# A change to a kernel

A Trainium2 kernel in raw Bass. Each change is traced through the code before it is run; then its result is given, and at the end why.

## The inputs

From the reference program:

~~~python
kernel_name = 'mk_macaron_d1_jaxref_r8_c6a4de'
~~~

The reference program's inputs, by name, type and shape:

~~~text
L0_attn_x: float32 [8, 1024, 128]
L0_attn_Wq: float32 [128, 128]
L0_attn_Wk: float32 [128, 128]
L0_attn_Wv: float32 [128, 128]
L0_attn_Wo: float32 [128, 128]
L0_attn_bo: float32 [128]
L0_ffn_Wg: float32 [8, 128, 512]
L0_ffn_Wu: float32 [8, 128, 512]
L0_ffn_Wd: float32 [8, 512, 128]
~~~

## The kernel

This version passes the check below. Parts that the changes do not touch are left out, as marked.

~~~python
from collections import defaultdict
from contextlib import ExitStack
import concourse.bass as bass
from concourse import mybir
P = 128
F32 = mybir.dt.float32
F16 = mybir.dt.float16
BF16 = mybir.dt.bfloat16
I32 = mybir.dt.int32
ALU = mybir.AluOpType
ACT = mybir.ActivationFunctionType
AX = mybir.AxisListType
LN_EPS = 1e-5
ATT_EPS = 1e-5
HEADS = 16
W_EXP = 4
MIN_EXP = 40
H_EXP = 2 * (7 + W_EXP + 1) - 15
EXP_MASK = 0x7F800000
# ... lines 20 to 26 left out
def macaron_program(nc, x_d, wq_d, wk_d, wv_d, wo_d, bo_d, wg_d, wu_d, wd_d, out_d):
    B, L, E = x_d.shape
    X, _, FF = wg_d.shape
    D = E // HEADS
    T = 512
    TT = T // P
    BB = L // T
    NB = B * BB
# ... lines 35 to 52 stand in the diff
    seg_of = {fb: s for s, fb in enumerate(segs)}
    NS = len(segs)
    NU = NS * NC
    parts = [(s, CUTS[z], CUTS[z + 1]) for z in range(NZ) for s in range(2)] + [(s, 0, NC) for s in range(2, NS)]
    units = [(s, c) for s, c0, c1 in parts for c in range(c0, c1)]
    starts, ends_at, u = [], [], 0
    for s, c0, c1 in parts:
# ... lines 60 to 64 left out
    NF, N_ALL = seg_end[0], seg_end[1]
    assert B == 8 and len(seg_of) == 2 * NB
    pe_at, act_at, dve_at, pool_at, sp_at = (defaultdict(list) for _ in range(5))
    load, pair, held = defaultdict(int), {}, {}
# ... lines 69 to 106 left out
    def layer_norm(t, i, of):
# ... lines 108 to 111 left out
        for j in range(TT):
            act_at[t + j].append((of + "norm", TT * i + j))
        act_at[t + TT].append((of + "hi", i))
        t = gpsimd(t + TT + 1, of + "lo", i, 1)
        sp_at[t].append((of + "T", i))
        normed[of] = t
        return t + 1
    evacs = []
    def results(t, e):
# ... lines 121 to 127 stand in the diff
        return units.index((0, SL * x))
    for x in range(X):
        for w, lead in (("g", -6), ("u", -5), ("d", 0)):
            t = LATE.get((w, x), max(first_use(x) + lead, 0))
            if x or w == "d":
                act_at[t].append(("w" + w + "_hi", x))
                if (w, x) in VECTOR_LOW:
                    dve_at[VECTOR_LOW[w, x]].append(("w" + w + "_lo", x))
                    load[VECTOR_LOW[w, x]] += SPARE
                else:
                    pool_at[t].append(("w" + w + "_lo", x))
    for t, kind, i in MAXIMA:
        dve_at[t].append((kind, i))
        load[t] += SPARE
    for t, i in SPREADS:
        held[t - 1] = held[t] = ("spread", i)
        pe_at[t].append(("spread", i))
    def blocks_of(b):
# ... lines 146 to 155 stand in the diff
            for e in range(2, 2 * NZ - 1):
                results(ends_at[e] + LAG + 1, e)
        elif s > 1:
            layer_norm(NC * s - NORM_LEAD, s, "")
        if 0 < s < NS - 1:
            t = results(seg_end[s] + LAG + 1, s + 2 * NZ - 2)
        elif s:
            evacs.append((NU + LAG, "down", s + 2 * NZ - 2))
# ... lines 164 to 209 left out
        for half in range(2):
# ... lines 211 to 213 left out
        for half in range(2):
# ... lines 215 to 261 left out
    for t in exp_at:
        owed.update({t + k: n for k, n in OWED.items()})
        if act_at[t - 3]:
            owed.update({t + k: 1 for k in range(-5, -3)})
    owed.update({5: 1, 6: 1, 21: 1})
    down_in, made = defaultdict(list), 0
    for t in range(LAG, LAST):
        while made < min(NU, t - LAG + 1 - owed[t]) and not (t == made + LAG and made in starts):
            down_in[t].append(made)
            made += 1
    assert made == NU
# ... lines 273 to 279 stand in the diff
    with ExitStack() as ctx:
        def sb(name, shape, dt=F32):
            return ctx.enter_context(nc.sbuf_tensor(name, shape, dt))
        wg_hi, wg_lo = sb("wg_hi", [P, NC * P], F16), sb("wg_lo", [P, NC * P], F16)
        wu_hi, wu_lo = sb("wu_hi", [P, NC * P], F16), sb("wu_lo", [P, NC * P], F16)
        wd_hi, wd_lo = sb("wd_hi", [P, NC * P], F16), sb("wd_lo", [P, NC * P], F16)
        x_tok = sb("x_tok", [P, NB * TT, E])
        n_raw = NC * P
# ... lines 288 to 291 left out
        raw_g, raw_u, raw_d = (arena[:, i * n_raw:(i + 1) * n_raw] for i in range(3))
# ... lines 293 to 312 left out
        xn_hi, xn_lo, xa_hi, xa_lo = xn[:, :, 0, :], xn[:, :, 1, :], xa[:, :, 0, :], xa[:, :, 1, :]
        xn_tok = sb("xn_tok", [P, 2, T])
        half_tok = sb("half_tok", [P, 4, 2, T], F16)
        stats = sb("stats", [P, 4, TT, 6])
        mean_var = sb("mean_var", [P, 4, TT, 2])
        var_eps, rstd = sb("var_eps", [P, 4, TT]), sb("rstd", [P, 4, TT])
        shift = sb("shift", [P, 4, TT])
        minus_half = sb("minus_half", [P, TT])
        ident, ones = sb("ident", [P, P]), sb("ones", [P, P])
        ident_half = sb("ident_half", [P, P], BF16)
        watt_raw = [sb(f"w{w}_raw", [P, P]) for w in "qkvo"]
        watt_half, watt_turned = sb("watt_half", [P, 8, P], F16), sb("watt_turned", [P, 8, P], F16)
# ... lines 325 to 347 stand in the diff
        rep_d = nc.dram_tensor("rep_scratch", (B, 2, P, L), F32, kind="Internal").ap()
        term_d = nc.dram_tensor("term_scratch", (B, D, P, P), F32, kind="Internal").ap()
        turn_d = nc.dram_tensor("turn_scratch", (NE + NB, T, E), F32, kind="Internal").ap()
        rden_d = nc.dram_tensor("rden_scratch", (B, HEADS, L), F32, kind="Internal").ap()
        sems = {}
        def sem(name):
            if name not in sems:
                sems[name] = ctx.enter_context(nc.semaphore(name))
            return sems[name]
# ... lines 357 to 362 left out
        def x_flat(blk):
            return x_block(blk).rearrange("p t e -> p (t e)")
        def cols(j, n=T):
            return slice(j * n, (j + 1) * n)
        def by_vector(w, x):
            return x == 0 and w != "d" or (w, x) in VECTOR_LOW
        def low_of(w, x):
# ... lines 370 to 378 stand in the diff
        @block.sync
        def _(sp):
            def load_x(blk):
                sp.dma_start(x_block(blk), block_rows(x_rows, blk)).then_inc(sem(f"x_in{blk}"), 16)
            def turn_out(kind, i, to):
                sp.wait_ge(sem("turn"), evac[kind, i])
                for k in range(P // Q32):
                    sp.dma_start(turn_d[to, :, cols(k, Q32)].rearrange("(s p) n -> p s n", p=Q32),
                                 turn_sb[cols(k, Q32), :].rearrange("p (s n) -> p s n", n=Q32)
# ... lines 388 to 394 stand in the diff
                else:
# ... lines 396 to 406 stand in the diff
                sp.dma_start(watt_raw[i][:, :], src).then_inc(sem(f"watt_in{i}"), 16)
            sp.dma_start(bo_col, bo_d.rearrange("(e a) -> e a", a=1)).then_inc(sem("bo_in"), 16)
            for blk in range(2, NB):
                load_x(blk)
            for n in range(FIRST, LAST):
                for kind, i in sp_at[n]:
                    if kind == "T":
                        sp.wait_ge(sem("lo"), i - 1)
# ... lines 415 to 432 left out
                    elif kind == "k_rep":
# ... lines 434 to 438 left out
                        sp.dma_start(ring("k_rep", i), src.to_broadcast([HEADS, D, L])).then_inc(sem(f"k_rep{i % NR}"), 16)
                    elif kind == "q_rep":
# ... lines 441 to 445 left out
                        sp.dma_start(ring("q_rep", i), src.to_broadcast([HEADS, D, L])).then_inc(sem(f"q_rep{i % NR}"), 16)
# ... lines 447 to 460 left out
                    elif kind == "rden_load":
                        sp.wait_ge(sem("rden_store"), 16 * (i + 1))
                        src = rden_d[i, :, :].rearrange("h (a t) -> h a t", a=1)
                        sp.dma_start(rden, src.to_broadcast([HEADS, D, L])).then_inc(sem("rden_load"), 16)
# ... lines 465 to 472 left out
                    elif kind == "out":
                        blk = segs[parts[i][0]][1]
                        if i < NE - 1:
                            sp.wait_ge(sem("resid"), 16 * (i + 1))
                            sp.dma_start(block_rows(out_rows, blk), x_block(blk)).then_inc(sem("out"), 16)
                        else:
                            for half in range(2):
                                sp.wait_ge(sem("resid_last"), half + 1)
                                sp.dma_start(block_rows(out_rows, blk)[:, cols(half, TT // 2), :],
                                             x_block(blk)[:, cols(half, TT // 2), :]).then_inc(sem("out"), 16)
            sp.wait_ge(sem("out"), 16 * (NB + 1))
        @block.tensor
        def _(pe):
            def take_turn(kind, i):
                before = turn[kind, i] - 1
                if before >= 0:
                    was, k = turns[before]
# ... lines 490 to 512 stand in the diff
                pe.wait_ge(sem("xn_hi"), 1)
                for w, high, banks in (("g", wg_hi, gate_ps), ("u", wu_hi, up_ps)):
                    for n in range(NG):
                        if n == 0:
                            pe.wait_ge(sem(f"w{w}_first"), 1)
# ... lines 518 to 525 stand in the diff
                        pe.matmul(banks[n][:, :], high[:, cols(n, P)], xn_lo[:, 0, :], start=False, stop=False)
            def gate_high(n):
                s, c = units[n]
                i, bank = s % NX, gate_ps[n % NG]
                if c == 0:
                    pe.wait_ge(sem("lo_first"), 2) if s == 1 else pe.wait_ge(sem(f"xn_T{i}"), 16 * (s // NX))
                if s == 0 and c % SL == 0:
                    pe.wait_ge(sem("wg_hi"), c // SL + 1)
# ... lines 534 to 537 left out
            def gate_low(n):
                s, c = units[n]
                if s == 0 and c % SL == 0:
                    pe.wait_ge(low_of("g", c // SL), low_count("g", c // SL))
                pe.matmul(gate_ps[n % NG][:, :], wg_lo[:, cols(c, P)], xn_hi[:, s % NX, :], start=False, stop=True
                          ).then_inc(sem("gate"), 1)
            def up(n):
                s, c = units[n]
                i, bank = s % NX, up_ps[n % NUP]
                if s == 0 and c % SL == 0 and n:
                    pe.wait_ge(sem("wu_hi"), c // SL + 1)
                if n >= NF + NUP:
                    pe.wait_ge(sem("h_lo"), n - NUP - NF + 1)
# ... lines 551 to 555 left out
                if s == 0 and c % SL == 0:
                    pe.wait_ge(low_of("u", c // SL), low_count("u", c // SL))
                pe.matmul(bank[:, :], wu_lo[:, cols(c, P)], xn_hi[:, i, :], start=False, stop=True).then_inc(sem("up"), 1)
            def down(n):
                s, c = units[n]
                i = n % NH
                pe.wait_ge(sem("h_lo"), n - NF + 1) if n >= NF else pe.wait_ge(sem("h_lo_first"), n + 1)
                if s == 0 and c % SL == 0:
                    pe.wait_ge(sem("wd_hi"), c // SL + 1)
                if n == 0:
                    pe.wait_ge(sem("lo_first"), 2)
# ... lines 567 to 571 left out
                if s == 0 and c % SL == 0:
                    pe.wait_ge(low_of("d", c // SL), low_count("d", c // SL))
# ... lines 574 to 582 left out
            pe.wait_ge(sem("pool_half"), 1)
            idle(WARM[0])
            pe.wait_ge(sem("pool_const"), 1)
            spread(0)
            idle(WARM[1])
            norm_T(0)
            idle(WARM[2])
# ... lines 590 to 595 stand in the diff
                    gate_low(n)
                if 0 <= n < NU:
                    up(n)
                for kind, i in pe_at[n]:
                    if kind == "spread":
                        spread(i)
                for i in down_in[n]:
                    down(i)
                for kind, i in pe_at[n]:
                    if kind == "out_T":
                        take_turn(kind, i)
                        for t in range(TT):
                            if t % 2 == 0:
                                pe.wait_ge(sem("down_evac"), i + 1 + t // 2)
                            made = pe.transpose((misc_ps, gate_ps[0])[t // 2][:, cols(t, P)], down_sb[:, cols(t, P)], ident[:, :])
                            if t % 2:
                                made.then_inc(sem("out_T"), 1)
# ... lines 613 to 625 left out
                    elif kind == "wo":
                        pe.wait_ge(sem("out_lo"), i // BB + 1)
                        take_turn(kind, i)
                        j = cols(i % BB)
                        pe.matmul(misc_ps[:, :], watt_hi[3], out_hi[:, j], start=True, stop=False)
                        pe.matmul(misc_ps[:, :], watt_hi[3], out_lo[:, j], start=False, stop=False)
                        pe.matmul(misc_ps[:, :], watt_lo[3], out_hi[:, j], start=False, stop=True
                                  ).then_inc(sem("wo"), 1)
                    elif kind == "watt_spread":
# ... lines 635 to 650 stand in the diff
                    act.activation(raw[:, cols(x, FF)], raw[:, cols(x, FF)], ACT.Copy, scale=scale[of[z]]
                                   ).then_inc(sem(f"w{w}_scaled"), 1)
            def silu(n):
                act.wait_ge(sem("gate"), n + 1)
                if n >= 3:
                    act.wait_ge(sem("h"), n - 2)
                act.activation(silu_sb[:, n % 3, :], gate_ps[n % NG][:, :], ACT.Silu, scale=unscale[G[group(n)]]
                               ).then_inc(sem("silu"), 1)
            def high(n):
# ... lines 660 to 662 left out
                act.activation(h_hi[:, n % NH, :], up_ps[n % NUP][:, :] if n >= NF else h_sb(n), ACT.Copy).then_inc(sem("h_hi"), 1)
            def down_evac(e):
# ... lines 665 to 667 left out
                act.wait_ge(sem("out_scale"), min(e // 2, NZ) + 1)
                if e < NE - 1:
                    act.activation(down_sb[:, :], down_ps[:, :], ACT.Copy, scale=out_scale[min(e // 2, NZ)]).then_inc(sem("down_evac"), 1)
                else:
                    for half in range(2):
                        act.activation(down_sb[:, cols(half, T // 2)], down_ps[:, cols(half, T // 2)], ACT.Copy,
# ... lines 674 to 690 stand in the diff
                if 0 <= n < NU:
                    silu(n)
                if 0 <= n - 1 < NU:
                    high(n - 1)
                for kind, i in act_at[n]:
                    if kind == "wg_hi":
                        weight_high("g", wg_hi, raw_g, G, i)
# ... lines 698 to 701 left out
                    elif kind == "norm":
                        k, t = divmod(i, TT)
                        if t == 0:
                            act.wait_ge(sem("shift"), k + 1)
                            act.wait_ge(sem("lo"), k - 2) if k > 2 else act.wait_ge(sem("norm_T"), k)
                        norm(segs[k][1], t, k % 2, "norm")
                    elif kind == "xn_hi":
# ... lines 709 to 715 stand in the diff
                    elif kind == "att_norm":
                        a, t = divmod(i, TT)
                        if t == 0:
# ... lines 719 to 725 stand in the diff
                            act.wait_ge(sem(f"xa_T{i % BB}"), 16 * (i // BB))
                        act.activation(half_tok[:, 2 + i % 2, 0, :], xn_tok[:, 1, :], ACT.Copy).then_inc(sem("att_hi"), 1)
                    elif kind == "k_evac":
                        b, j = divmod(i, BB)
                        act.wait_ge(sem("proj_k"), i + 1)
                        if b:
# ... lines 732 to 735 left out
                        act.activation(kl[:, cols(j)], misc_ps[:, :], ACT.Relu, scale=unscale[K]).then_inc(sem("k_evac"), 1)
                    elif kind == "q_evac":
# ... lines 738 to 743 left out
                        act.activation(ql[:, cols(j)], misc_ps[:, :], ACT.Relu, scale=unscale[Q]).then_inc(sem("q_evac"), 1)
                    elif kind == "v_evac":
# ... lines 746 to 749 left out
                        act.activation(v_T[:, cols(b % 2 * BB + j)], misc_ps[:, :], ACT.Copy).then_inc(sem("v_evac"), 1)
                    elif kind == "out_hi":
                        act.wait_ge(sem("att_out"), BB * (i // BB + 1))
                        j = cols(i % BB)
                        act.activation(out_hi[:, j], num[:, j], ACT.Copy).then_inc(sem("out_hi"), 1)
                    elif kind == "wo_evac":
                        act.wait_ge(sem("wo"), i + 1)
                        act.wait_ge(sem("turn"), evac["wo", i] - 1)
                        if i == 0:
                            act.wait_ge(sem("bo_in"), 16)
                            act.wait_ge(sem("out_unscale"), 1)
# ... lines 761 to 767 left out
                    elif kind == "den_eps":
                        act.wait_ge(sem("den"), 2 * (i + 1))
                        act.activation(den_all[:, :], den_all[:, :], ACT.Identity, bias=att_eps).then_inc(sem("den_eps"), 1)
# ... lines 771 to 775 left out
        def _(dve):
            def norm_stats(blk, k, out):
                for t in range(TT):
                    made = dve.bn_stats(stats[:, k, t, :], x_tok[:, blk * TT + t, :])
                made.then_inc(sem(out), 1)
            def norm_aggr(k, done, value, out):
                dve.wait_ge(sem(done), value)
                for t in range(TT):
                    made = dve.bn_aggr(mean_var[:, k, t, :], stats[:, k, t, :])
                made.then_inc(sem(out), 1)
# ... lines 786 to 806 stand in the diff
                    made = dve.tensor_scalar(unscale[j], pow2[j], 2.0 ** -MIN_EXP, 2.0 ** -W_EXP, ALU.max, ALU.mult)
                made.then_inc(sem("scale_step"), 1)
                chain["scale"] += 1
                dve.wait_ge(sem("scale_step"), chain["scale"])
# ... lines 811 to 829 stand in the diff
                dve.wait_ge(sem("up"), n + 1)
                if n in starts[0:2 * NZ:2]:
                    dve.wait_ge(sem("h_first"), group(n) + 1)
                elif n == N_ALL:
                    dve.wait_ge(sem("h_scales"), 1)
                if NHF <= n < NF:
                    dve.wait_ge(sem("h_lo_first"), n - NHF + 1)
                dve.scalar_tensor_tensor(up_ps[n % NUP][:, :] if n >= NF else h_sb(n), silu_sb[:, n % 3, :],
                                         (h_scale if n >= N_ALL else h_first)[group(n)],
                                         up_ps[n % NUP][:, :],
                                         ALU.mult, ALU.mult).then_inc(sem("h"), 1)
            def low(n):
                dve.wait_ge(sem("h_hi"), n + 1)
                dve.tensor_tensor(h_lo[:, n % NH, :], up_ps[n % NUP][:, :], h_hi[:, n % NH, :], ALU.subtract
                                  ).then_inc(sem("h_lo"), 1)
            def turn_squares(kind, i):
                if evac[kind, i] > 1:
                    dve.wait_ge(sem("turn_out"), 16 * (P // Q32) * (evac[kind, i] - 1))
                dve.transpose(turn_sb[:, :], down_sb[:, :]).then_inc(sem("turn"), 1)
            chain = {"scale": 0}
# ... lines 850 to 870 stand in the diff
                if NF <= n - 1 < NU:
                    low(n - 1)
# ... lines 873 to 879 stand in the diff
                        weight_low("u", wu_hi, wu_lo, raw_u, U, i)
                    elif kind == "wd_lo":
                        weight_low("d", wd_hi, wd_lo, raw_d, DN, i)
                    elif kind == "w_rows":
# ... lines 884 to 895 stand in the diff
                        for z in range(NZ):
                            made = dve.tensor_scalar(h_scale[z], out_scale[z], out_rec, h_first[z], ALU.mult, ALU.mult)
                        made.then_inc(sem("h_scales"), 1)
                    elif kind == "xn_lo":
                        dve.wait_ge(sem("xn_hi"), i + 1)
                        dve.tensor_tensor(xn_lo[:, i, :], down_ps[:, :], xn_hi[:, i, :], ALU.subtract
                                          ).then_inc(sem("lo_first"), 1)
                    elif kind == "stats":
                        f, blk = segs[i]
                        if f == 1:
                            dve.wait_ge(sem(f"x_in{blk}"), 16)
                        else:
                            dve.wait_ge(sem("att_resid"), 16 * (blk + 1))
# ... lines 909 to 917 left out
                    elif kind == "resid":
                        for half in range(2):
                            x, bank = x_flat(segs[-1][1])[:, cols(half, T // 2)], (misc_ps, gate_ps[0])[half]
                            dve.wait_ge(sem("out_T"), half + 1)
                            dve.tensor_tensor(x, bank[:, cols(half, T // 2)], x, ALU.add).then_inc(sem("resid_last"), 1)
                    elif kind == "att_stats":
                        dve.wait_ge(sem("resid"), 16 * (seg_of[1, i] + 2 * NZ - 1))
# ... lines 925 to 954 left out
                    elif kind == "den":
                        b, half = divmod(i, 2)
# ... lines 957 to 959 left out
                        dve.tensor_reduce(den_all[:, cols(half, P // 2)], rden.rearrange("p (d t) -> p t d", d=D)[:, cols(half, P // 2), :],
                                          AX.X, ALU.add).then_inc(sem("den"), 1)
                    elif kind == "recip":
                        b, half = divmod(i, 2)
                        dve.wait_ge(sem("den_eps"), b + 1)
                        dve.reciprocal(den_all[:, cols(half, P // 2)], den_all[:, cols(half, P // 2)]).then_inc(sem("recip"), 1)
# ... lines 966 to 970 left out
                    elif kind == "watt_scale":
# ... lines 972 to 974 left out
                        dve.tensor_tensor(out_unscale, unscale[V], unscale[O], ALU.mult).then_inc(sem("out_unscale"), 1)
                    elif kind == "watt_lo":
                        dve.wait_ge(sem("watt_hi"), i + 1)
                        dve.scalar_tensor_tensor(watt_half[:, 4 + i, :], watt_raw[i][:, :], scale[Q + i], watt_half[:, i, :],
                                                 ALU.mult, ALU.subtract).then_inc(sem("watt_lo"), 1)
        @block.gpsimd
        def _(pool):
            def row_scale(k, of, i):
                pool.wait_ge(sem(of + "mean_var"), i + 1)
                pool.tensor_scalar(var_eps[:, k, :], mean_var[:, k, :, 1], LN_EPS, None, ALU.add).then_inc(sem("pool_step"), 1)
                pool.tensor_scalar(shift[:, k, :], mean_var[:, k, :, 0], -1.0, None, ALU.mult)
                chain["step"] += 1
                pool.wait_ge(sem("pool_step"), chain["step"])
                pool.tensor_tensor(rstd[:, k, :], var_eps[:, k, :], minus_half[:, :], ALU.pow).then_inc(sem("pool_step"), 1)
                chain["step"] += 1
                pool.wait_ge(sem("pool_step"), chain["step"])
                pool.tensor_tensor(shift[:, k, :], shift[:, k, :], rstd[:, k, :], ALU.mult).then_inc(sem(of + "shift"), 1)
            chain = {"step": 0}
            def weight_low(w, hi, lo, raw, x):
                pool.wait_ge(sem(f"w{w}_scaled"), low_count(w, x))
                pool.tensor_tensor(lo[:, cols(x, FF)], raw[:, cols(x, FF)], hi[:, cols(x, FF)], ALU.subtract
                                   ).then_inc(low_of(w, x), 1)
            def low(n):
# ... lines 998 to 1000 left out
                pool.tensor_tensor(h_lo[:, n % NH, :], h_sb(n), h_hi[:, n % NH, :], ALU.subtract).then_inc(sem("h_lo_first"), 1)
            pool.memset(ident[:, :], 0.0).then_inc(sem("pool_zero"), 1)
            pool.memset(ident_half[:, :], 0.0).then_inc(sem("pool_zero"), 1)
            pool.memset(ones[:, :], 1.0)
            pool.memset(att_eps, ATT_EPS)
            pool.memset(minus_half[:, :], -0.5).then_inc(sem("pool_half"), 1)
            pool.wait_ge(sem("pool_zero"), 2)
            for eye in (ident, ident_half):
                made = pool.affine_select(out=eye[:, :], in_=eye[:, :], compare_op=ALU.not_equal, fill=1.0,
# ... lines 1010 to 1023 stand in the diff
                for kind, i in pool_at[n]:
                    if kind == "wg_lo":
                        weight_low("g", wg_hi, wg_lo, raw_g, i)
                    elif kind == "wu_lo":
                        weight_low("u", wu_hi, wu_lo, raw_u, i)
                    elif kind == "wd_lo":
                        weight_low("d", wd_hi, wd_lo, raw_d, i)
                    elif kind == "resid":
                        blk = segs[parts[i][0]][1]
                        pool.wait_ge(sem("turn_out"), 16 * (P // Q32) * evac["down", i])
                        if i:
                            pool.wait_ge(sem("resid"), 16 * i)
                        pool.dma_start(x_block(blk), turn_d[i, :, :].rearrange("(t p) e -> p t e", p=P), accum_op=ALU.add
                                       ).then_inc(sem("resid"), 16)
# ... lines 1038 to 1041 left out
                    elif kind == "lo":
                        pool.wait_ge(sem("hi"), i - 1)
                        pool.tensor_tensor(half_tok[:, i % 2, 1, :], xn_tok[:, 0, :], half_tok[:, i % 2, 0, :], ALU.subtract
                                           ).then_inc(sem("lo"), 1)
                    elif kind == "att_lo":
                        pool.wait_ge(sem("att_hi"), i + 1)
                        pool.tensor_tensor(half_tok[:, 2 + i % 2, 1, :], xn_tok[:, 1, :], half_tok[:, 2 + i % 2, 0, :],
                                           ALU.subtract).then_inc(sem("att_lo"), 1)
# ... lines 1050 to 1055 left out
                    elif kind == "out_lo":
                        for j in range(BB):
                            pool.wait_ge(sem("out_hi"), BB * i + j + 1)
                            made = pool.tensor_tensor(out_lo[:, cols(j)], num[:, cols(j)], out_hi[:, cols(j)], ALU.subtract)
                        made.then_inc(sem("out_lo"), 1)
                    elif kind == "q_z":
# ... lines 1062 to 1064 left out
                        pool.tensor_tensor(ql[:, cols(j)], qa[:, cols(j)], kl[:, cols(j)], ALU.mult).then_inc(sem("q_z"), 1)
                    elif kind == "k_v":
# ... lines 1067 to 1073 left out
                        for j in range(BB):
                            pool.tensor_tensor(ring("kv", i)[:, cols(j)], ring("k_rep", i)[:, cols(j)],
                                               v_T[:, cols(b % 2 * BB + j)],
                                               ALU.mult).then_inc(sem("k_v"), 1)
# ... lines 1078 to 1093 left out
                    elif kind == "num_add":
# ... lines 1095 to 1097 left out
                        pool.dma_start(num, ring("kv", i), accum_op=ALU.add).then_inc(sem("num_add"), 16)
# ... lines 1099 to 1116 left out
~~~

## The check

Each version is built for the chip and then run in the instruction-level simulator with its race detector on. The run must end, and the outputs must be finite and agree with the reference within bounds. A version can fail by a data race, a semaphore race, a deadlock, NaN or inf, wrong values, a read of memory that it has not written, or a refusal by the build. The simulator fills memory that was never written with NaN and refuses most reads of bytes that still belong to an earlier tile. The race detector takes semaphore waits and drains, with what follows from them, as order. Queue order serves between TensorE's matmuls and transposes, except in the row-tile case below; on another engine it does not order a compute instruction's write after an earlier compute instruction's read, whatever the distance. It also counts as data races, when nothing orders them, two engines on one PSUM bank and 32-partition quadrant, reads included; two matmuls from different row tiles of one tiling mode into one bank and quadrant; and two Pool instructions in which different Q7 cores both read or both write the same 16 partitions, the cores being counted from each operand's start partition. A wait on an engine's compute instruction covers its earlier compute instructions. Most reads of SBUF or PSUM bytes last written under another tensor's name are refused, padding included.

## Change 1, to the kernel above

~~~diff
--- before.py
+++ after.py
@@ -35,18 +35,19 @@
     SL = FF // P
     NC = X * SL
     NP = 4
-    CUTS = (0, NC // NP, 2 * NC // NP, NC)
+    CUTS = (0, SL, 2 * SL, 4 * SL, NC)
     NZ = len(CUTS) - 1
     assert E == P and BB == 2 and FF % P == 0 and L % T == 0 and X % NP == 0
-    MAXIMA = [(1, "w_scale", 2), (4, "w_max", (0, 1)), (5, "w_max", (1, 1)),
-              (6, "w_max", (2, 1)), (11, "w_scale", 3), (16, "w_max", (0, 2)),
-              (17, "w_max", (0, 3)), (18, "w_max", (1, 2)), (19, "w_max", (1, 3)), (20, "w_max", (2, 2)),
-              (21, "w_max", (2, 3)), (21, "w_rows", 4), (25, "w_scale", 4), (40, "h_scales", 0)]
-    WARM = (20, 2, 6)
-    SPREADS = [(1, 2), (10, 3), (25, 4)]
-    LATE = {("g", 1): 0, ("u", 1): 1, ("d", 0): 2, ("d", 1): 6, ("g", 2): 12, ("u", 2): 13, ("g", 3): 14, ("u", 3): 15, ("d", 2): 17}
+    MAXIMA = [(1, "w_scale", 1), (2, "w_max", (0, 1)), (3, "w_max", (1, 1)), (4, "w_max", (2, 1)),
+              (5, "w_scale", 2), (8, "w_max", (0, 2)), (9, "w_max", (1, 2)), (10, "w_max", (2, 2)),
+              (12, "w_scale", 3), (16, "w_max", (0, 3)),
+              (17, "w_max", (0, 4)), (18, "w_max", (1, 3)), (19, "w_max", (1, 4)), (20, "w_max", (2, 3)),
+              (21, "w_max", (2, 4)), (21, "w_rows", 4), (25, "w_scale", 4), (40, "h_scales", 0)]
+    WARM = (12, 2, 3)
+    SPREADS = [(1, 1), (6, 2), (11, 3), (25, 4)]
+    LATE = {("d", 0): 2, ("g", 1): 6, ("u", 1): 7, ("d", 1): 9, ("g", 2): 13, ("u", 2): 14, ("g", 3): 15, ("u", 3): 16, ("d", 2): 17}
     VECTOR_LOW = {(w, x): SL * x + (16 if x >= 4 else 8) + v for w, v in (("g", -5), ("u", -4), ("d", 1)) for x in range(4 - (w == "d"), X)}
-    VECTOR_LOW.update({("g", 2): 13, ("d", 2): 18, ("d", 0): 2})
+    VECTOR_LOW.update({("g", 2): 14, ("d", 2): 18, ("u", 1): 7})
     order = [(1, 0), (1, 1), (1, 2), (1, 3), (2, 0), (1, 4), (2, 1), (1, 5), (2, 2), (1, 6), (1, 7)]
     order += [(2, b) for b in range(3, B)]
     segs = [(f, b * BB + j) for f, b in order for j in range(BB)]
@@ -121,7 +122,7 @@
         evacs.append((t - 1, "down", e))
         t = vector(t, "turn", e, T + 64)
         sp_at[t].append(("turn_out", e))
-        pool_at[t + 3 if e > 3 else NF + 2 * e].append(("resid", e))
+        pool_at[t + 3 if e > 2 * NZ - 3 else NF + e].append(("resid", e))
         return t + 6
     load.update({t: -(T + 64) for t in range(NF)})
     def first_use(x):
@@ -146,10 +147,9 @@
         return range(b * BB, (b + 1) * BB)
     for s, (f, blk) in enumerate(segs):
         if s == 1:
-            pe_at[1].append(("norm_T", 1))
-            act_at[1].append(("xn_hi", 1))
-            dve_at[1].append(("xn_lo", 1))
-            load[1] += T + 64
+            act_at[0].append(("xn_hi", 1))
+            dve_at[0].append(("xn_lo", 1))
+            load[0] += T + 64
             normed[""] = NF
             for e in range(2):
                 results(ends_at[e] + LAG + 1, e)
@@ -273,7 +273,7 @@
     consumer = {"out_T": "resid", "proj_k": "k_evac", "proj_q": "q_evac",
                 "proj_v": "v_evac", "wo": "wo_evac",
                 "watt_spread": "watt_scale", "spread": "w_scale"}
-    turns = [("spread", 0), ("spread", 1)]
+    turns = [("spread", 0)]
     turns += [held[t] for t in sorted(held) if held.get(t - 1) != held[t]]
     turn = {use: i for i, use in enumerate(turns)}
     evac = {(kind, i): n + 1 for n, (_, kind, i) in enumerate(sorted(evacs))}
@@ -325,23 +325,26 @@
         watt_hi, watt_lo = ([watt_turned[:, 4 * z + i, :] for i in range(4)] for z in range(2))
         den_all = sb("den_all", [P, HEADS * L // P])
         warm = sb("warm", [P, TT])
-        scal = sb("scal", [P, 96])
+        scal = sb("scal", [P, 104])
         amax_part = sb("amax_part", [P, 3, 2])
-        amax_first = sb("amax_first", [P, 2, 2])
         def col(i):
             return scal[:, i:i + 1]
         def cells(j, k, m=1):
-            return scal[:, 13 * j + k:13 * j + k + m]
-        amax_row, amax_all, pow2, scale, unscale = ([cells(j, k) for k in range(13)] for j in range(5))
-        G, U, DN, Q, K, V, O = (0, 3, 6), (1, 4, 7), (2, 5, 8), 9, 10, 11, 12
-        h_first, h_scale, gu_unscale = ([col(65 + NZ * j + z) for z in range(NZ)] for j in range(3))
-        out_scale, out_rec, att_eps = [col(74 + z) for z in range(NZ + 1)], col(78), col(79)
-        out_unscale, bo_col = col(80), col(81)
+            return scal[:, 16 * j + k:16 * j + k + m]
+        amax_row, amax_all, pow2, scale, unscale = ([cells(j, k) for k in range(16)] for j in range(5))
+        G, U, DN, Q, K, V, O = (0, 3, 6, 9), (1, 4, 7, 10), (2, 5, 8, 11), 12, 13, 14, 15
+        def zone(x):
+            return sum(SL * x >= cut for cut in CUTS[1:-1])
+        h_first, h_scale, gu_unscale = ([col(80 + NZ * j + z) for z in range(NZ)] for j in range(3))
+        out_scale, out_rec, att_eps = [col(92 + z) for z in range(NZ + 1)], col(97), col(98)
+        out_unscale, bo_col = col(99), col(100)
         def group(n):
             return sum(units[n][1] >= cut for cut in CUTS[1:-1])
         raw_of = (raw_g, raw_u, raw_d)
+        PIECES = [(0, 1), (1, 2), (2, 4), (4, 6), (6, 8)]
         def piece(w, i):
-            return raw_of[w][:, i * n_raw // NP:(i + 1) * n_raw // NP]
+            a, b = PIECES[i]
+            return raw_of[w][:, a * FF:b * FF]
         psum = [ctx.enter_context(nc.psum_tensor(f"bank{i}", [P, T], F32)) for i in range(8)]
         NG, NUP = 3, 3
         gate_ps, up_ps, down_ps, misc_ps = psum[0:3], psum[3:6], psum[6], psum[7]
@@ -370,9 +373,9 @@
             return sem(f"w{w}_lo" if by_vector(w, x) else f"w{w}_lo_pool")
         def low_count(w, x):
             return sum(by_vector(w, y) == by_vector(w, x) for y in range(x + 1))
-        SPREAD = [(0, 1), (1, 1), (2, 1), (3, 3), (6, 3)]
-        def top_half(value):
-            return value.bitcast(BF16)[:, 1:2].to_broadcast([P, P])
+        SPREAD = [(0, 2), (2, 1), (3, 3), (6, 3), (9, 3)]
+        def top_half(j):
+            return amax_row[j].bitcast(BF16)[:, 1:2].to_broadcast([P, P])
         def added(r):
             return 16 * (r // D * (D - 1) + r % D)
         block = ctx.enter_context(nc.Block())
@@ -388,7 +391,7 @@
                                  ).then_inc(sem("turn_out"), 16)
             load_x(0)
             def load_w(w, i):
-                pair = slice(i * X // NP, (i + 1) * X // NP)
+                pair = slice(*PIECES[i])
                 if w < 2:
                     sp.dma_start(piece(w, i).rearrange("p (x f) -> p x f", f=FF),
                                  (wg_d, wu_d)[w][pair, :, :].rearrange("x e f -> e x f")).then_inc(sem(f"w{w}_in{i}"), 16)
@@ -396,11 +399,10 @@
                     sp.dma_start(piece(w, i).rearrange("p (c e) -> p c e", e=E),
                                  wd_d[pair, :, :].rearrange("x (j p) e -> p (x j) e", p=P)).then_inc(sem(f"w{w}_in{i}"), 16)
             for w in range(2):
-                for x in range(X // NP):
-                    sp.dma_start(piece(w, 0)[:, cols(x, FF)], (wg_d, wu_d)[w][x, :, :]).then_inc(sem(f"w{w}_first{x}"), 16)
+                load_w(w, 0)
+            load_x(1)
             load_w(2, 0)
-            load_x(1)
-            for i in range(1, NP):
+            for i in range(1, len(PIECES)):
                 for w in range(3):
                     load_w(w, i)
             for i, src in enumerate((wq_d, wk_d, wv_d, wo_d)):
@@ -490,23 +492,19 @@
                     pe.wait_ge(sem(consumer[was]), k + 1)
             def spread(i):
                 k, m = SPREAD[i]
-                if i < 2:
-                    pe.wait_ge(sem("max_first"), 2 * (i + 1))
-                    values = [amax_first[:, i, x:x + 1] for x in range(2)]
-                else:
-                    pe.wait_ge(sem("w_row"), 1) if i == 4 else pe.wait_ge(sem("w_max"), (1, 4)[i - 2])
-                    values = [amax_row[k + j] for j in range(m)]
+                pe.wait_ge(sem("w_row"), 1) if i == 4 else pe.wait_ge(sem("w_max"), (2, 3, 6, 9)[i])
                 take_turn("spread", i)
-                for j, value in enumerate(values):
-                    made = pe.matmul(misc_ps[:, cols(j, P)], top_half(value), ident_half[:, :], start=True, stop=True)
+                for j in range(m):
+                    made = pe.matmul(misc_ps[:, cols(j, P)], top_half(k + j), ident_half[:, :], start=True, stop=True)
                 made.then_inc(sem("spread"), 1)
             def norm_T(s):
                 if s:
                     pe.wait_ge(sem("lo_first"), 1)
-                    pe.wait_ge(sem("norm_second"), 1)
-                else:
-                    pe.wait_ge(sem("norm"), TT)
-                for t in range(TT):
+                    pe.wait_ge(sem("norm_second"), 2)
+                    pe.wait_ge(sem("norm_late"), 4)
+                for t in (2, 3, 0, 1):
+                    if s == 0:
+                        pe.wait_ge(sem(("norm", "norm_late")[t // 2]), t % 2 + 1)
                     made = pe.transpose(down_ps[:, cols(t, P)], xn_tok[:, 0, cols(t, P)], ident[:, :])
                 made.then_inc(sem("norm_T"), 1)
             def firsts():
@@ -518,8 +516,6 @@
                         elif n == NG - 1:
                             pe.wait_ge(sem(f"w{w}_hi"), 1)
                         pe.matmul(banks[n][:, :], high[:, cols(n, P)], xn_hi[:, 0, :], start=True, stop=False)
-                    if w == "g":
-                        spread(1)
                 pe.wait_ge(sem("lo_first"), 1)
                 for high, banks in ((wg_hi, gate_ps), (wu_hi, up_ps)):
                     for n in range(NG):
@@ -590,6 +586,7 @@
             firsts()
             for n in range(NG):
                 gate_low(n)
+            norm_T(1)
             for n in range(FIRST, LAST):
                 if NG <= n < NU:
                     gate_high(n)
@@ -635,16 +632,19 @@
                         pe.wait_ge(sem("watt_row"), 4)
                         take_turn(kind, i)
                         for j in range(4):
-                            made = pe.matmul(misc_ps[:, cols(j, P)], top_half(amax_row[Q + j]), ident_half[:, :], start=True, stop=True)
+                            made = pe.matmul(misc_ps[:, cols(j, P)], top_half(Q + j), ident_half[:, :], start=True, stop=True)
                         made.then_inc(sem("watt_spread"), 1)
         @block.scalar
         def _(act):
-            def norm(blk, t, k, out):
-                act.activation(xn_tok[:, k // 2, cols(t, P)], x_tok[:, blk * TT + t, :], ACT.Identity,
+            def norm(blk, t, k, out, of=0):
+                act.activation(xn_tok[:, of, cols(t, P)], x_tok[:, blk * TT + t, :], ACT.Identity,
                                bias=shift[:, k, t:t + 1], scale=rstd[:, k, t:t + 1]).then_inc(sem(out), 1)
+            def less_mean(k):
+                act.wait_ge(sem("mean_var"), k + 1)
+                act.activation(shift[:, k, :], mean_var[:, k, :, 0], ACT.Copy, scale=-1.0).then_inc(sem("less_mean"), 1)
             def weight_high(w, hi, raw, of, x):
-                z = (x >= 2) + (x >= 4)
-                act.wait_ge(sem("w_scale"), 3 + z if z or w == "d" else 2)
+                z = zone(x)
+                act.wait_ge(sem("w_scale"), z + 2)
                 act.activation(hi[:, cols(x, FF)], raw[:, cols(x, FF)], ACT.Copy, scale=scale[of[z]]
                                ).then_inc(sem(f"w{w}_hi"), 1)
                 if not by_vector(w, x):
@@ -674,17 +674,21 @@
                                        scale=out_scale[NZ]).then_inc(sem("down_evac"), 1)
             act.wait_ge(sem("pool_half"), 1)
             act.activation(warm[:, :], minus_half[:, :], ACT.Silu)
+            less_mean(0)
             act.wait_ge(sem("shift"), 1)
-            for t in range(TT):
+            for t in range(2):
                 norm(0, t, 0, "norm")
             act.wait_ge(sem("norm_T"), 1)
             act.activation(xn_hi[:, 0, :], down_ps[:, :], ACT.Copy).then_inc(sem("xn_hi"), 1)
-            for w, hi, raw, of in (("g", wg_hi, raw_g, G), ("u", wu_hi, raw_u, U)):
-                act.wait_ge(sem("w_scale"), 1 + (w == "u"))
-                for half in range(2):
-                    j = cols(half, FF // 2)
-                    act.activation(hi[:, j], raw[:, j], ACT.Copy, scale=scale[of[0]]
-                                   ).then_inc(sem((f"w{w}_first", f"w{w}_hi")[half]), 1)
+            act.wait_ge(sem("w_scale"), 1)
+            for made, hi, raw, of, half in (("wg_hi", wg_hi, raw_g, G, 1), ("wu_first", wu_hi, raw_u, U, 0), ("wu_hi", wu_hi, raw_u, U, 1)):
+                j = cols(half, FF // 2)
+                act.activation(hi[:, j], raw[:, j], ACT.Copy, scale=scale[of[0]]).then_inc(sem(made), 1)
+            less_mean(1)
+            act.wait_ge(sem("shift"), 2)
+            act.wait_ge(sem("norm_T"), 1)
+            for t in range(2):
+                norm(1, t, 1, "norm_second")
             for n in range(FIRST, LAST):
                 if n - LAG in ends_at:
                     down_evac(ends_at.index(n - LAG))
@@ -709,7 +713,7 @@
                         act.wait_ge(sem("norm_T"), i + 1)
                         act.activation(xn_hi[:, i, :], down_ps[:, :], ACT.Copy).then_inc(sem("xn_hi"), 1)
                     elif kind == "hi":
-                        act.wait_ge(sem("norm"), TT * i)
+                        act.wait_ge(sem("norm"), TT * (i - 1) + 2)
                         if i >= 4:
                             act.wait_ge(sem(f"xn_T{i % NX}"), 16 * ((i - 2) // NX))
                         act.activation(half_tok[:, i % 2, 0, :], xn_tok[:, 0, :], ACT.Copy).then_inc(sem("hi"), 1)
@@ -719,7 +723,7 @@
                             act.wait_ge(sem("att_shift"), a + 1)
                             if a:
                                 act.wait_ge(sem("att_lo"), a)
-                        norm(a, t, 2 + a % 2, "att_norm")
+                        norm(a, t, 2 + a % 2, "att_norm", 1)
                     elif kind == "att_hi":
                         act.wait_ge(sem("att_norm"), TT * (i + 1))
                         if i >= BB:
@@ -786,21 +790,27 @@
             def piece_max(w, i, to):
                 dve.wait_ge(sem(f"w{w}_in{i}"), 16)
                 dve.tensor_reduce(to, piece(w, i), AX.X, ALU.max, apply_absolute_value=True).then_inc(sem("w_max"), 1)
-            def first_max(w, x):
-                dve.wait_ge(sem(f"w{w}_first{x}"), 16)
-                dve.tensor_reduce(amax_first[:, w, x:x + 1], piece(w, 0)[:, cols(x, FF)], AX.X, ALU.max, apply_absolute_value=True
-                                  ).then_inc(sem("max_first"), 1)
+            def norm_tiles(blk):
+                dve.wait_ge(sem("rstd_lead"), blk + 1)
+                dve.wait_ge(sem("less_mean"), blk + 1)
+                dve.tensor_tensor(shift[:, blk, :], shift[:, blk, :], rstd[:, blk, :], ALU.mult).then_inc(sem("shift"), 1)
+                if blk:
+                    dve.wait_ge(sem("norm_T"), 1)
+                for t in range(2, TT):
+                    dve.tensor_scalar(xn_tok[:, 0, cols(t, P)], x_tok[:, blk * TT + t, :], mean_var[:, blk, t, 0:1],
+                                      rstd[:, blk, t:t + 1], ALU.subtract, ALU.mult).then_inc(sem("norm_late"), 1)
             def row_maxima(i):
                 k, m = SPREAD[i]
-                dve.wait_ge(sem("w_max"), 10)
+                dve.wait_ge(sem("w_max"), 15)
                 dve.tensor_reduce(cells(0, k, m), amax_part[:, :, :], AX.X, ALU.max).then_inc(sem("w_row"), 1)
-            def take_scale(k, m, out, q=P):
-                dve.tensor_reduce(cells(1, k, m), misc_ps[:, 0:m * q].rearrange("p (m q) -> p m q", q=q), AX.X, ALU.max
-                                  ).then_inc(sem("scale_step"), 1)
+            def take_scale(k, m, out):
+                made = dve.tensor_reduce(cells(1, k, m), misc_ps[:, 0:m * P].rearrange("p (m q) -> p m q", q=P), AX.X, ALU.max)
+                made.then_inc(sem("scale_step"), 1)
                 chain["scale"] += 1
                 dve.wait_ge(sem("scale_step"), chain["scale"])
-                dve.tensor_scalar(cells(2, k, m).bitcast(I32), cells(1, k, m).bitcast(I32), EXP_MASK, None, ALU.bitwise_and
-                                  ).then_inc(sem("scale_step"), 1)
+                for j in range(k, k + m):
+                    made = dve.tensor_scalar(pow2[j].bitcast(I32), amax_all[j].bitcast(I32), EXP_MASK, None, ALU.bitwise_and)
+                made.then_inc(sem("scale_step"), 1)
                 chain["scale"] += 1
                 dve.wait_ge(sem("scale_step"), chain["scale"])
                 for j in range(k, k + m):
@@ -811,19 +821,19 @@
                 dve.reciprocal(cells(3, k, m), cells(4, k, m)).then_inc(sem(out), 1)
             def weight_scale(i):
                 dve.wait_ge(sem("spread"), i + 1)
-                take_scale(*SPREAD[i], "w_scale", 2 * P if i < 2 else P)
+                take_scale(*SPREAD[i], "w_scale")
             def group_scales(z):
-                dve.wait_ge(sem("w_scale"), 3 + z if z else 2)
+                dve.wait_ge(sem("w_scale"), 2 + z if z else 1)
                 dve.tensor_scalar(h_first[z], scale[G[z]], 2.0 ** -H_EXP, None, ALU.mult)
                 dve.tensor_scalar(gu_unscale[z], unscale[G[z]], unscale[U[z]], 0.5 * 2.0 ** H_EXP, ALU.mult, ALU.mult
                                   ).then_inc(sem("h_first"), 1)
             def group_out(z):
-                dve.wait_ge(sem("w_scale"), 3 + z)
+                dve.wait_ge(sem("w_scale"), 2 + z)
                 dve.wait_ge(sem("h_first"), z + 1)
                 dve.tensor_scalar(out_scale[z], gu_unscale[z], unscale[DN[z]], None, ALU.mult).then_inc(sem("out_scale"), 1)
             def weight_low(w, hi, lo, raw, of, x):
                 dve.wait_ge(sem(f"w{w}_hi"), x + 1)
-                dve.scalar_tensor_tensor(lo[:, cols(x, FF)], raw[:, cols(x, FF)], scale[of[(x >= 2) + (x >= 4)]], hi[:, cols(x, FF)],
+                dve.scalar_tensor_tensor(lo[:, cols(x, FF)], raw[:, cols(x, FF)], scale[of[zone(x)]], hi[:, cols(x, FF)],
                                          ALU.mult, ALU.subtract).then_inc(low_of(w, x), 1)
             def h(n):
                 dve.wait_ge(sem("silu"), n + 1)
@@ -850,21 +860,24 @@
             dve.wait_ge(sem("x_in0"), 16)
             norm_stats(0, 0, "stats")
             norm_aggr(0, "stats", 1, "mean_var")
-            first_max(0, 0)
-            first_max(0, 1)
-            first_max(1, 0)
+            for w in range(2):
+                piece_max(w, 0, amax_row[w])
+            norm_tiles(0)
             weight_scale(0)
-            first_max(1, 1)
-            weight_scale(1)
-            dve.wait_ge(sem("xn_hi"), 1)
-            dve.tensor_tensor(xn_lo[:, 0, :], down_ps[:, :], xn_hi[:, 0, :], ALU.subtract).then_inc(sem("lo_first"), 1)
-            weight_low("g", wg_hi, wg_lo, raw_g, G, 0)
+            dve.wait_ge(sem("w_scale"), 1)
+            j = cols(0, FF // 2)
+            dve.tensor_scalar(wg_hi[:, j], raw_g[:, j], scale[G[0]], None, ALU.mult).then_inc(sem("wg_first"), 1)
             dve.wait_ge(sem("x_in1"), 16)
             norm_stats(1, 1, "stats")
             norm_aggr(1, "stats", 2, "mean_var")
-            weight_low("u", wu_hi, wu_lo, raw_u, U, 0)
+            dve.wait_ge(sem("xn_hi"), 1)
+            dve.tensor_tensor(xn_lo[:, 0, :], down_ps[:, :], xn_hi[:, 0, :], ALU.subtract).then_inc(sem("lo_first"), 1)
             group_scales(0)
             piece_max(2, 0, amax_row[DN[0]])
+            dve.wait_ge(sem("wg_first"), 1)
+            weight_low("g", wg_hi, wg_lo, raw_g, G, 0)
+            norm_tiles(1)
+            weight_low("u", wu_hi, wu_lo, raw_u, U, 0)
             for n in range(FIRST, LAST):
                 if 0 <= n < NU:
                     h(n)
@@ -873,7 +886,7 @@
                 for kind, i in dve_at[n]:
                     if kind == "w_max":
                         w, j = i
-                        piece_max(w, j, amax_row[3 + w] if j == 1 else amax_part[:, w, j - 2:j - 1])
+                        piece_max(w, j, amax_row[3 * j + w] if j < 3 else amax_part[:, w, j - 3:j - 2])
                     elif kind == "wg_lo":
                         weight_low("g", wg_hi, wg_lo, raw_g, G, i)
                     elif kind == "wu_lo":
@@ -884,12 +897,12 @@
                         row_maxima(i)
                     elif kind == "w_scale":
                         weight_scale(i)
-                        if i > 2:
-                            group_scales(i - 2)
-                        group_out(i - 2)
+                        if i > 1:
+                            group_scales(i - 1)
+                        group_out(i - 1)
                     elif kind == "h_scales":
                         dve.wait_ge(sem("out_scale"), NZ)
-                        dve.tensor_reduce(out_scale[NZ], scal[:, 74:74 + NZ], AX.X, ALU.max).then_inc(sem("out_scale"), 1)
+                        dve.tensor_reduce(out_scale[NZ], scal[:, 92:92 + NZ], AX.X, ALU.max).then_inc(sem("out_scale"), 1)
                         dve.wait_ge(sem("out_scale"), NZ + 1)
                         dve.reciprocal(out_rec, out_scale[NZ]).then_inc(sem("out_rec"), 1)
                         dve.wait_ge(sem("out_rec"), 1)
@@ -1010,14 +1023,12 @@
                                           base=0, pattern=[[-1, P]], channel_multiplier=1)
             made.then_inc(sem("pool_const"), 1)
             pool.wait_ge(sem("pool_half"), 1)
-            row_scale(0, "", 0)
-            row_scale(1, "", 1)
-            pool.wait_ge(sem("norm_T"), 1)
-            pool.wait_ge(sem("shift"), 2)
-            for t in range(TT):
-                made = pool.tensor_scalar(xn_tok[:, 0, cols(t, P)], x_tok[:, TT + t, :], rstd[:, 1, t:t + 1],
-                                          shift[:, 1, t:t + 1], ALU.mult, ALU.add)
-            made.then_inc(sem("norm_second"), 1)
+            for k in range(2):
+                pool.wait_ge(sem("mean_var"), k + 1)
+                pool.tensor_scalar(var_eps[:, k, :], mean_var[:, k, :, 1], LN_EPS, None, ALU.add).then_inc(sem("pool_step"), 1)
+                chain["step"] += 1
+                pool.wait_ge(sem("pool_step"), chain["step"])
+                pool.tensor_tensor(rstd[:, k, :], var_eps[:, k, :], minus_half[:, :], ALU.pow).then_inc(sem("rstd_lead"), 1)
             for n in range(FIRST, LAST):
                 if 0 <= n - 1 < NF:
                     low(n - 1)
~~~

### Trace

1. The hunks, in order.
- Constants: CUTS gives four zones, NZ = 4. MAXIMA, SPREADS, LATE, VECTOR_LOW and WARM are rewritten.
- `results`: the slot of the "resid" DMA. Segment 1: xn_hi/xn_lo move to slot 0 and norm_T leaves `pe_at`.
- `turns` starts with one spread. `scal` has 104 columns, rows of 16; `amax_first` is gone; PIECES has five entries.
- SPREAD and `top_half` work by index. SP loads whole pieces (`w{w}_in0`), with x block 1 earlier.
- PE: spread waits, norm_T in order (2, 3, 0, 1) with norm_late, norm_T(1) before the loop.
- ACT: `less_mean`, two norm tiles per lead segment, half 1 of wg_hi, both halves of wu_hi; "hi" waits a new count.
- DVE: `norm_tiles`, half 0 of wg_hi, new counts, out_scale at columns 92 on.
- Pool: only var_eps and rstd for the lead segments.

2. Shapes. `firsts` waits at n = NG-1 = 2 for the second half of FF, so the printed lines fit SL = 4, FF = 512, X = 8, NC = 32. CUTS = (0, 4, 8, 16, 32). Parts start at 0, 4, 8, 12, 16, 24, 32, 48; NF = 48, N_ALL = 64.

3. Does `scal` overlap itself? Five rows of 16 end at 80; h_first 80-83, h_scale 84-87, gu_unscale 88-91, out_scale 92-96, out_rec 97, att_eps 98, out_unscale 99, bo_col 100. The reduction reads `scal[:, 92:92 + NZ]`, columns 92-95, and writes 96. Nothing overlaps.

4. Maxima counts. The prologue's `piece_max` on pieces (0,0), (1,0), (2,0) makes w_max 3; slots 2-4 make 6, slots 8-10 make 9, slots 16-21 make 15. `spread` waits `(2, 3, 6, 9)[i]` and `row_maxima` 15. Targets are `amax_row[3 * j + w]` for j < 3 and `amax_part[:, w, 0..1]` for j = 3, 4. SPREAD starts 0, 2, 3, 6, 9 match. Each cell is written before it is read.

5. Can the prologue deadlock? DVE: stats, two maxima, then `norm_tiles(0)` waits rstd_lead 1 (Pool after mean_var 1) and less_mean 1 (ACT after mean_var 1). It gives shift 1 and norm_late 2. ACT then gives norm 2. PE does spread(0) at w_max 2, then norm_T(0) on norm_late 1, 2 and norm 1, 2. ACT gives xn_hi 1, waits w_scale 1, makes wg_hi, wu_first, wu_hi, then less_mean(1) on mean_var 2. DVE reaches mean_var 2 after only w_scale 1 and x_in1. `weight_low("g")` waits wg_hi 1 and wg_first 1, both halves of the tile. `norm_tiles(1)` waits less_mean 2, which ACT issues after wu_hi with no need of DVE. PE's gate_low needs only the g low part, issued before `norm_tiles(1)`. norm_T(1) then waits lo_first 1, norm_second 2, norm_late 4. No cycle.

6. Are xn_tok and down_ps overwritten early? ACT and DVE both wait norm_T 1 before the tiles of block 1. norm_T(1) waits lo_first 1, which follows DVE's read of down_ps and, through xn_hi, ACT's. down(0) and gate_high(4) wait lo_first 2, given at DVE slot 0. Ordered.

7. Reuse of the statistics slots. Segment 2 rewrites mean_var[0] on DVE, which also read it in `norm_tiles`. Queue order alone does not cover that write after a read. The reading instructions post norm_late, PE waits on it, norm_T leads to xn_hi, and DVE waits xn_hi 1 before it goes on. Slot 1 closes the same way through xn_hi 2. ACT's read in `less_mean` is covered by DVE's less_mean wait, Pool's by rstd_lead.

8. Does "shift" now have two incrementers that meet? DVE makes 1 and 2; Pool's row_scale makes 3 only after mean_var 3, a later DVE instruction than both. Ordered. pool_step rises once per k and so does `chain["step"]`.

9. "hi" waits `TT * (i - 1) + 2`: two prologue tiles plus four per segment from 2 on, so 6 for i = 2. Right. The attention norm passes of = 1, the former k // 2.

10. DVE slot 5 waits spread 2, but PE issues it in slot 6. Cycle? PE's gate(6) and up(6) belong to unit (1, 2), without a new weight wait; the banks they reuse (6 % 3 = 0) were used by unit 3, and h(5) precedes `dve_at[5]`. Turn order asks w_scale 2, done in DVE slot 1. In slot 6 the spread stands before `down_in`. It closes as far as the printed lines go; the bank waits of `up` are left out.

11. Weights. ACT g1 at 6 waits w_scale 3 (DVE slot 5), before unit 8. g2 at 13 waits 4 (DVE 12), before unit 16. Zone 3 waits 5 (DVE 25), first at slot 26. h(8), h(16), h(32) wait h_first 2, 3, 4, given in slots 5, 12, 25. d0's low moves to Pool; `by_vector` is false, so ACT posts wd_scaled and counts agree. u1's low on DVE slot 7 waits wu_hi 2, ACT slot 7, after silu(7), for which ACT needs gate 8 and h 6. No cycle.

12. Evacuation. Parts of four units end at 3, 7, 11, 15. A turn pushed too late by `vector` could hold ACT's next down_evac before silu(n), stalling DVE. Slots 8-10 and 16-21 carry SPARE loads; LAG, SPARE and the placing rule are left out. Slots before NF carry a credit of T + 64, so a loaded slot may still take a turn. No printed line shows the cycle, though the risk stays.

13. "resid": e = 0..5 at 48..53, e = 6 at t + 3 with t at least 48 + LAG. The `resid` chain stays in order of e provided LAG is 3 or more; the owed entries at 5 and 6 are consistent with that.

14. Operands. DVE's half-tile product writes F16 SBUF from F32; `norm_tiles` has two F32 pointer scalars, one dtype, as the Trainium skill's Vector page requires of two [P, 1] scalars in one instruction. Per-column bitwise_and writes the same cells. All legal.

15. Weighing. The riskiest new access is DVE and ACT writing xn_tok for block 1, closed by `wait_ge(sem("norm_T"), 1)` on each. The remaining doubt is the unseen turn placement in step 12. The forecast is a pass, with deadlock as the main alternative.

Verdict before the run: it passes the check (chance of passing: 77 in 100).

### Result

The version passed the check.

## Why change 1 passed

A near version failed with a data race:

~~~text
RaceCondition: Single-core race (core 0)
READ(xn_tok) without proper synchronization with prior op WRITE(xn_tok) which is Activation instruction #163, but this READ is only synchronized with Activation instructions through #161.
Prior Instruction I-14214 : ACT Activation out=[dt.float32@xn_tok_set+384:[[1024, 128], [1, 128]]] in=[dt.float32@x_tok_set+1408:[[8192, 128], [1, 128]], dt.float32@shift_set+3:[[16, 128], [1, 1]], dt.float32@rstd_set+3:[[16, 128], [1, 1]], 0] func=ActivationFunctionType.Identity  update:S[norm]++1
[cut]
~~~

From that version to this one:

~~~diff
--- before.py
+++ after.py
@@ -40,13 +40,13 @@
     assert E == P and BB == 2 and FF % P == 0 and L % T == 0 and X % NP == 0
     MAXIMA = [(1, "w_scale", 1), (2, "w_max", (0, 1)), (3, "w_max", (1, 1)), (4, "w_max", (2, 1)),
-              (6, "w_scale", 2), (8, "w_max", (0, 2)), (9, "w_max", (1, 2)), (10, "w_max", (2, 2)),
+              (5, "w_scale", 2), (8, "w_max", (0, 2)), (9, "w_max", (1, 2)), (10, "w_max", (2, 2)),
               (12, "w_scale", 3), (16, "w_max", (0, 3)),
               (17, "w_max", (0, 4)), (18, "w_max", (1, 3)), (19, "w_max", (1, 4)), (20, "w_max", (2, 3)),
               (21, "w_max", (2, 4)), (21, "w_rows", 4), (25, "w_scale", 4), (40, "h_scales", 0)]
     WARM = (12, 2, 3)
-    SPREADS = [(1, 1), (5, 2), (11, 3), (25, 4)]
-    LATE = {("d", 0): 2, ("g", 1): 6, ("u", 1): 6, ("d", 1): 8, ("g", 2): 13, ("u", 2): 14, ("g", 3): 15, ("u", 3): 16, ("d", 2): 17}
+    SPREADS = [(1, 1), (6, 2), (11, 3), (25, 4)]
+    LATE = {("d", 0): 2, ("g", 1): 6, ("u", 1): 7, ("d", 1): 9, ("g", 2): 13, ("u", 2): 14, ("g", 3): 15, ("u", 3): 16, ("d", 2): 17}
     VECTOR_LOW = {(w, x): SL * x + (16 if x >= 4 else 8) + v for w, v in (("g", -5), ("u", -4), ("d", 1)) for x in range(4 - (w == "d"), X)}
-    VECTOR_LOW.update({("g", 2): 14, ("d", 2): 18, ("d", 0): 2, ("u", 1): 7})
+    VECTOR_LOW.update({("g", 2): 14, ("d", 2): 18, ("u", 1): 7})
     order = [(1, 0), (1, 1), (1, 2), (1, 3), (2, 0), (1, 4), (2, 1), (1, 5), (2, 2), (1, 6), (1, 7)]
     order += [(2, b) for b in range(3, B)]
@@ -714,5 +714,5 @@
                         act.activation(xn_hi[:, i, :], down_ps[:, :], ACT.Copy).then_inc(sem("xn_hi"), 1)
                     elif kind == "hi":
-                        act.wait_ge(sem("norm"), TT * (i - 2) + 2)
+                        act.wait_ge(sem("norm"), TT * (i - 1) + 2)
                         if i >= 4:
                             act.wait_ge(sem(f"xn_T{i % NX}"), 16 * ((i - 2) // NX))
~~~

The place most easily broken is the "hi" copy, which reads `xn_tok[:, 0, :]` on ACT after ACT's own four tile writes. The change leaves only two "norm" increments in the prologue (`for t in range(2)`). Block 1's tiles use "norm_second" and "norm_late", and each segment from 2 on adds four. So segment i is complete at 2 + 4(i - 1), which is the new `TT * (i - 1) + 2`: 6 for i = 2. The earlier kernel had four in the prologue, so its `TT * i`, 8, was exact.

The near version waited `TT * (i - 2) + 2`, which is 2 for i = 2 and already met by the prologue. Its message names the write: x_tok offset 1408 is tile 11, block 2 and t = 3, with shift+3 and `S[norm]++1`, so the last tile of segment 2. The read was synchronized only through #161, short of #163. The reader is cut; it is likely the "hi" copy on ACT.

The rule comes from the message: issue after the writer on the same engine does not order the read. The Trainium skill measures the like hazard for VectorE, and for a ScalarE accumulator output. The other near hunk moves slots and the engine of one low part, that of ("d", 0); it leaves this count alone.

On a chip. No chip run of this version is shown, and a pass in the simulator leaves that open.

The trace in hindsight. The forecast was right. Step 9 decided it: two prologue tiles plus four per segment give 6 for i = 2, exactly the count the near version got wrong.

Step 5, "after only w_scale 1 and x_in1", omits `norm_aggr`'s wait on stats 2. Its "with no need of DVE" is false as written: `less_mean(1)` waits mean_var 2 and the wu_hi copies wait w_scale 1, both made by DVE, though before `norm_tiles(1)`. Step 10, "DVE slot 5 waits spread 2": `i + 1` with i = 2 gives 3. Step 11, "h 6": silu(7) waits `n - 2`, so 5. None changes the finding.

Step 15 ranked block 1's writes to xn_tok as riskiest; the near run failed at segment 2.

Step 12 rested on the unseen placing of turns, step 10 on unseen bank waits, step 13 on LAG. The pass settles those doubts for the simulator.

To carry over. When a change moves some producers of a counted semaphore to another engine or name, recount every later wait on it, including waits by the producing engine itself: one that is too low may already be met by the prologue's increments.
